# A change to a kernel

A Trainium2 kernel in raw Bass. Each change is traced through the code before it is run; then its result is given, and at the end why.

## The inputs

The reference program's inputs, by name, type and shape:

~~~text
L0_attn_x: float32 [2, 512, 256]
L0_attn_Wq: float32 [256, 256]
L0_attn_bq: float32 [256]
L0_attn_Wk: float32 [256, 256]
L0_attn_bk: float32 [256]
L0_attn_Wv: float32 [256, 256]
L0_attn_bv: float32 [256]
L0_ffn_gate_w: float32 [64, 256]
L0_ffn_w_gate_up: float32 [64, 352, 256]
L0_ffn_w_down: float32 [64, 256, 176]
L0_ffn_ws_gate_up: float32 [704, 256]
L0_ffn_ws_down: float32 [256, 352]
~~~

## The kernel

This version passes the check below. Parts that the changes do not touch are left out, as marked.

~~~python
from contextlib import ExitStack
import concourse.bass as bass
from concourse import mybir
P = 128
T, H = 1024, 256
NC = T // P
E, TOPK, F = 64, 6, 176
FS = 352
HEADS, D = 8, 32
HG = P // D
NG = H // P
SEQ_CHUNKS = 4
ROW = H + E
EXTRA = 2
TILES = E + EXTRA
RING = 16
TILE_BITS = 7
F1 = P
F2 = F - F1
W1C = 2 * 2 * F + H
RESID_ROWS = T + P
Y_BUFS = 4
BIG = 3.0e38
UNCHOSEN = 4096.0
SKIP = 4096
SUM_CHUNKS = 3
C32 = {}
_at = 0
for _n, _w in (("ident", P), ("mask8", 8), ("padrow", 1), ("iota_e", E), ("slot_e", E), ("slot_x", E), ("iota_s", P), ("gc", NG), ("bdmask", P), ("kscale", H), ("qscale", NG * P), ("decay", HEADS * P)):
    C32[_n] = (_at, _at + _w)
    _at += _w
C32W = _at
C32_LATE = C32["gc"][0]
LATE = 4
AHEAD = 8
FIRST_LOADS = 12
WARM_UP = 14
PACE = 3
LOOP_PACE = 2
# ... lines 40 to 45 left out
def build(nc, x, wq, wkv, bq, bkv, gate, sgu, sdn, w1, w2, c32, c16, out):
    f32, f16, i32 = mybir.dt.float32, mybir.dt.float16, mybir.dt.int32
    ALU = mybir.AluOpType
    ACT = mybir.ActivationFunctionType
    AX = mybir.AxisListType.X
    table = nc.dram_tensor("table", [T, ROW], f32, kind="Internal").ap()
    routed = nc.dram_tensor("routed", [(TILES + 1) * P, H], f32, kind="Internal").ap()
    resid = nc.dram_tensor("resid", [RESID_ROWS, H], f32, kind="Internal").ap()
    with ExitStack() as ctx:
        def sb(name, shape, dt=f32):
            return ctx.enter_context(nc.sbuf_tensor(name, shape, dt))
        def sem(name):
            return ctx.enter_context(nc.semaphore(name))
        k32 = sb("k32", [P, C32W])
        k16 = sb("k16", [P, C16W], f16)
        def c_32(n):
            return k32[:, C32[n][0]:C32[n][1]]
        def c_16(n):
            return k16[:, C16[n][0]:C16[n][1]]
        ident = c_32("ident")
        def slab(name, words):
            return sb(name, [P, words])
        def view(s, at, *dims, dt=f32):
            n = 1
            for d in dims:
                n *= d
            v = s[:, at:at + n * mybir.dt.size(dt) // 4]
            if dt != f32:
                v = v.bitcast(dt)
            names = "abcd"[:len(dims)]
            return v.rearrange(f"p ({' '.join(names)}) -> p {' '.join(names)}", **dict(zip(names, dims)))
        tab_slab = slab("tab_slab", NC * ROW)
        tab = view(tab_slab, 0, NC, ROW)
        x_again = view(tab_slab, 0, NC, H)
        x_slab = slab("x_slab", NC * H)
        x_sb = view(x_slab, 0, NC, H)
        qT = view(x_slab, 0, NG, T)
# ... lines 83 to 87 left out
        early_w = slab("early_w", 3 * NG * H)
# ... lines 89 to 91 left out
        bkv_sb = sb("bkv_sb", [P, 2 * H])
        sdn_sb = sb("sdn_sb", [P, 3, H])
        LG = NC * (E + 2)
        NE = NC * E
# ... lines 96 to 101 left out
        digits = slab("digits", AHEAD * ROW)
# ... lines 103 to 109 left out
        state = view(route, 0, 2, NG, P)
        st_t = view(route, 3 * NE, P)
# ... lines 112 to 139 left out
        with nc.sbuf_tensor("w1_ring", [P, RING * W1C], f32) as ring:
            w1_sb = view(ring, 0, RING, W1C)
        with nc.sbuf_tensor("first_slots", [P, FIRST_LOADS * W1C], f32), \
                nc.sbuf_tensor("xn_hi", [P, NG, T], f32) as xn_hi, nc.sbuf_tensor("xn_lo0", [P, T], f32) as xn_lo0:
            pass
        qsT = sb("qsT", [P, NG, T])
        kT = sb("kT", [P, NG, T])
        sact_hi, sact_lo = sb("sact_hi", [P, 3, T]), sb("sact_lo", [P, 3, T])
        sdn_hi = sb("sdn_hi", [P, 3, H])
        pT = sb("pT", [P, 4, HG * P])
        slab("end_of_ring", RING * W1C - 2 * NG * T - 6 * T - 3 * H - 4 * HG * P)
        with nc.sbuf_tensor("first_w2_slots", [P, FIRST_LOADS * H], f32), \
                nc.sbuf_tensor("wkv_lo", [P, NG, 2 * H], f32) as wkv_lo:
            pass
        w2_slab = slab("w2_slab", RING * H)
        w2_sb = view(w2_slab, 0, RING, H)[0:F2]
        ks = view(w2_slab, 0, NC, H)
        stmp = view(w2_slab, NC * H, 2, 512)
        gcol = sb("gcol", [P, AHEAD], i32)
        rows = view(digits, 0, AHEAD, ROW)
        xT_both = sb("xT_both", [P, 4, H])
        xT, xT_lo = xT_both[:, 0:2, :], xT_both[:, 2:4, :]
        wkv_hi = xT_both.rearrange("p (k a) h -> p k (a h)", k=NG)
        sdn_lo = xT_both[:, 0:3, :]
        sg = sb("sg", [P, 2, F])
        act = sb("act", [P, 2, 2 * P])
        aT = sb("aT", [P, 2, 2 * P])
        with nc.sbuf_tensor("xn_lo1", [P, T], f32) as xn_lo1:
            xn_lo = (xn_lo0, xn_lo1)
        y = sb("y", [P, Y_BUFS, H])
        sprod = y.rearrange("p (a b) h -> p a (b h)", a=2)
        kv = sb("kv", [P, NC, 2 * H])
        with nc.sbuf_tensor("one_hots", [P, 24 * NE // 2], f32) as hots:
            lo_hot = view(hots, 0, NC * 8, 16, 8, dt=f16)
            hi_hot = view(hots, 16 * NE // 2, 8, NC, E, dt=f16)
        total = aT
        w_split = slab("w_split", 6 * 4 * F)
        w_hi = view(w_split, 0, 4, 4 * F)
        w_lo = view(w_split, 4 * 4 * F, 2, 4 * F)
        part_sb = [view(w_split, 0, TOPK, H), view(w_split, TOPK * H, TOPK, H), view(early_w, 0, TOPK, H)]
        sgu_sb = sb("sgu_sb", [P, NG, 2 * FS])
        res = sb("res", [P, 2, H])
        banks = ctx.enter_context(nc.psum_tensor("ps", [P, 8, 512], f32))
        ps = [banks[:, b, :] for b in range(8)]
        x_in = [sem(f"x_in{n}") for n in range(4)]
        ident_in = sem("ident_in")
# ... lines 186 to 190 left out
        bias_in = sem("bias_in")
# ... lines 192 to 210 left out
        kv_ps, kv_sb = sem("kv_ps"), sem("kv_sb")
# ... lines 212 to 217 left out
        y_ps, y_sb = sem("y_ps"), sem("y_sb")
        y_out = [sem(f"y_out{b}") for b in range(Y_BUFS)]
        resid_done, zero_row_out, keys_ready = sem("resid_done"), sem("zero_row_out"), sem("keys_ready")
        parts_in = [sem(f"parts_in{n}") for n in range(SUM_CHUNKS)]
        parts_read = sem("parts_read")
# ... lines 223 to 226 left out
        late_in = sem("late_in")
        x_again_in = sem("x_again_in")
        sgu_ps, stmp_sb = sem("sgu_ps"), sem("stmp_sb")
        kvb_ready, qs_ready, ks_ready = sem("kvb_ready"), sem("qs_ready"), sem("ks_ready")
        prod_sb, shi_sb, slo_sb = sem("prod_sb"), sem("shi_sb"), sem("slo_sb")
        sdn_hi_ready, sdn_lo_ready = sem("sdn_hi_ready"), sem("sdn_lo_ready")
        kT_ps, kT_a, kT_v = sem("kT_ps"), sem("kT_a"), sem("kT_v")
        s_ps, p_sb = sem("s_ps"), sem("p_sb")
        o_ps, st_ps, st_sb = sem("o_ps"), sem("st_ps"), sem("st_sb")
        res_sb = sem("res_sb")
        out_done = [sem("out_done0"), sem("out_done1")]
        sp_waited, pool_waited = sem("sp_waited"), sem("pool_waited")
        x_v = x.rearrange("(c p) h -> p c h", p=P)
        out_v = out.rearrange("(c p) h -> p c h", p=P)
        resid_v = resid[0:T, :].rearrange("(c p) h -> p c h", p=P)
        table_v = table.rearrange("(c p) h -> p c h", p=P)
        def rr(ap):
            return ap.bitcast(mybir.dt.float32r)
        def bc(ap, shape):
            return ap.unsqueeze(2).to_broadcast(shape)
        ov_steps = sem("ov_steps")
        LO_POOL = 3
        LISTED = (8, 12)
        def fetched_at(k):
            if k < RING - AHEAD:
                return k
            return k - LATE if RING - AHEAD <= k - LATE < RING + EXTRA - AHEAD else None
        def y_stores(b):
            return 16 * len(range(b, TILES, Y_BUFS))
        block = ctx.enter_context(nc.Block())
        @block.sync
        def _(sp):
# ... lines 259 to 262 left out
            sp.dma_start(wq_sb[:], wq).then_inc(wq_in, 16)
            sp.dma_start(bq_sb[:], bq).then_inc(bias_in, 16)
            sp.dma_start(bkv_sb[:], bkv.partition_broadcast(P)).then_inc(bias_in, 16)
            sp.dma_start(k16[:], c16).then_inc(c16_in, 16)
            sp.dma_start(wkv_sb[:], wkv).then_inc(wkv_in, 16)
            sp.dma_start(k32[:, P:C32_LATE], c32[:, P:C32_LATE]).then_inc(c32_in, 16)
            def load_expert(slot, e):
                sp.dma_start(w1_sb[:, slot, :], w1[e, :, :]).then_inc(w_in[slot], 16)
                sp.dma_start(w2_sb[:, slot, :], w2[e, :, :]).then_inc(w_in[slot], 16)
            for s in range(RING):
                if s == FIRST_LOADS:
# ... lines 274 to 279 left out
            sp.dma_start(resid[T:RESID_ROWS, :], x[0:P, :]).then_inc(resid_done, 16)
            sp.dma_start(routed[TILES * P:(TILES + 1) * P, :], zero[:]).then_inc(zero_row_out, 16)
            def store_tile(t, k, row):
                sp.wait_ge(y_sb, t + 1)
                sp.sem_inc(sp_waited, 1)
                sp.dma_start(row, y[:, k % Y_BUFS, :]).then_inc(y_out[k % Y_BUFS], 16)
            with sp.Fori(0, E // RING - 1) as i:
                for s in range(RING):
                    store_tile(i * RING + s, s, routed[bass.ds((i * RING + s) * P, P), :])
                    sp.wait_ge(w_in[(s - LOOP_PACE) % RING], i * 32 + (64 if s >= LOOP_PACE else 32))
                    e = i * RING + (RING + s)
                    sp.dma_start(w1_sb[:, s, :], w1[bass.ds(e, 1), :, :].rearrange("a p c -> p (a c)"))\
# ... lines 292 to 314 left out
            with sp.If(n_ov > 0):
                with sp.Fori(0, n_ov) as j:
                    sp.wait_ge(y_ps, j + TILES)
                    sp.sem_inc(sp_waited, 1)
                    sp.wait_ge(ov_expert_ready, j + (EXTRA + 1))
# ... lines 320 to 327 left out
            for n in range(2):
                sp.dma_start(x_again[:, 4 * n:4 * n + 4, :], resid_v[:, 4 * n:4 * n + 4, :]).then_inc(x_again_in, 16)
            for c in range(NC):
                sp.wait_ge(res_sb, c + 1)
                sp.dma_start(out_v[:, c, :], res[:, c % 2, :]).then_inc(out_done[c % 2], 16)
            for k in range(2):
                sp.wait_ge(out_done[k], 16 * (NC // 2))
        @block.gpsimd
        def _(pool):
            nc.gpsimd.memset(zero[:], 0.0).then_inc(zero_ready, 1)
            nc.gpsimd.memset(silu_try[:], 0.0).then_inc(silu_zero, 1)
            nc.gpsimd.memset(act[:], 0.0).then_inc(act_zero, 1)
            pool.wait_ge(xn_ready, NC)
            pool.dma_start(table_v[:, :, 0:H], tab[:, :, 0:H]).then_inc(table_out, 16)
            G = nc.gpsimd
            for k in range(NG):
                pool.wait_ge(xhi_ready, k + 1)
                G.tensor_tensor(rr(xn_lo[k][:]), xnT[:, k, :], xn_hi[:, k, :], ALU.subtract).then_inc(xlo_ready, 1)
            pool.wait_ge(wkv_hi_ready, 1)
            G.tensor_tensor(rr(wkv_lo[:]), wkv_sb[:], wkv_hi, ALU.subtract).then_inc(wkv_lo_ready, 1)
            pool.wait_ge(chosen_ready, 1)
            pool.wait_ge(ex_ready, NC)
# ... lines 350 to 364 left out
            def gather(r):
                pool.indirect_dma_start(
                    out=rows[:, r, :], out_offset=None, in_=table,
                    in_offset=bass.IndirectOffsetOnAxis(ap=gcol[:, r:r + 1], axis=0),
                    bounds_check=T - 1, oob_is_err=False).then_inc(rows_in[r], 16)
            def gather_parts(c):
                if c >= SUM_CHUNKS:
                    pool.wait_ge(parts_read, c - SUM_CHUNKS + 1)
                for k in range(TOPK):
                    pool.indirect_dma_start(
                        out=part_sb[c % SUM_CHUNKS][:, k, :], out_offset=None, in_=routed,
                        in_offset=bass.IndirectOffsetOnAxis(ap=key_idx[:, c * 8 + k:c * 8 + k + 1], axis=0),
                        bounds_check=TILES * P, oob_is_err=False).then_inc(parts_in[c % SUM_CHUNKS], 16)
            pool.wait_ge(gcol_ready, 1)
            for r in range(AHEAD):
                gather(r)
            def fetch(t, k):
                pool.wait_ge(gcol_ready, t + 2)
                pool.sem_inc(pool_waited, 1)
                gather(k % AHEAD)
            fetch(0, 0)
            with pool.Fori(0, E // RING - 1) as i:
                for k in range(1, RING + 1):
                    fetch(i * RING + k, k)
            for k in range(1, RING + EXTRA + 1):
                if fetched_at(k) is not None:
                    fetch(E - RING + fetched_at(k), fetched_at(k))
            pool.wait_ge(ov_ready, 1)
            n_ov = pool.value_load(ov_n[0:1, 0:1], min_val=0, max_val=E - 1)
            with pool.If(n_ov > 0):
                with pool.Fori(0, n_ov) as j:
                    pool.wait_ge(ov_idx_ready, j + 1)
                    pool.sem_inc(pool_waited, 1)
                    pool.indirect_dma_start(
                        out=rows[:, 0, :], out_offset=None, in_=table,
                        in_offset=bass.IndirectOffsetOnAxis(ap=ov_idx[:, 0:1], axis=0),
                        bounds_check=T - 1, oob_is_err=False).then_inc(ov_rows_in, 16)
                    pool.wait_ge(y_sb, j + (TILES + 1))
                    pool.wait_ge(resid_done, j * 16 + 32)
                    pool.sem_inc(pool_waited, 1)
                    pool.indirect_dma_start(
                        out=resid, out_offset=bass.IndirectOffsetOnAxis(ap=ov_idx[:, 1:2], axis=0),
                        in_=y[:, 0, :], in_offset=None, compute_op=ALU.add).then_inc(resid_done, 16)
            pool.wait_ge(y_ps, n_ov + TILES)
            pool.sem_inc(pool_waited, 1)
            pool.wait_ge(sdn_hi_ready, 2)
            G.tensor_tensor(rr(sdn_lo[:, 0:2, :]), sdn_sb[:, 0:2, :], sdn_hi[:, 0:2, :], ALU.subtract)\
                .then_inc(sdn_lo_ready, 1)
            last = FS - 2 * P
            G.tensor_tensor(rr(sdn_lo[0:last, 2, :]), sdn_sb[0:last, 2, :], sdn_hi[0:last, 2, :], ALU.subtract)\
                .then_inc(sdn_lo_ready, 1)
            def low_product(n):
                rows_n = P if n % 3 < 2 else last
                cols = slice((n // 3) * 512, (n // 3 + 1) * 512)
                pool.wait_ge(shi_sb, n + 1)
                G.tensor_tensor(rr(sact_lo[0:rows_n, n % 3, cols]), sprod[0:rows_n, n % 2, :],
                                sact_hi[0:rows_n, n % 3, cols], ALU.subtract).then_inc(slo_sb, 1)
            low_product(0)
            pool.wait_ge(keys_ready, 1)
            pool.wait_ge(zero_row_out, 16)
            for b in range(Y_BUFS):
                pool.wait_ge(y_out[b], y_stores(b))
            for n in range(1, 6):
                low_product(n)
                if n < 4:
                    gather_parts(n - 1)
            for c in range(3, NC):
                gather_parts(c)
        @block.scalar
        def _(act_e):
            act_e.wait_ge(var_ready, 1)
            nc.scalar.activation(rs[:, 1, :], rs[:, 0, :], ACT.Sqrt).then_inc(std_ready, 1)
            for n in range(2):
                act_e.wait_ge(xnT_ps, n + 1)
                nc.scalar.copy(xnT[:, 0, n * 512:(n + 1) * 512], ps[n][:]).then_inc(xnT_a, 1)
            for k, ready in enumerate((xnT_a, xnT_v)):
                act_e.wait_ge(ready, 2)
                nc.scalar.copy(rr(xn_hi[:, k, :]), xnT[:, k, :]).then_inc(xhi_ready, 1)
            act_e.wait_ge(wkv_in, 16)
            nc.scalar.copy(rr(wkv_hi), wkv_sb[:]).then_inc(wkv_hi_ready, 1)
            act_e.wait_ge(shifted_ready, 1)
            for c in range(NC):
                nc.scalar.activation(ex[:, c, :], lg[:, c, 0:E], ACT.Exp, bias=neg_max[:, c:c + 1],
                                     accum_out=sm[:, 0, c:c + 1]).then_inc(ex_ready, 1)
            act_e.wait_ge(bias_in, 32)
            for n in range(4):
                if n == 2:
# ... lines 452 to 460 left out
            def split_w(i, k):
                t = i * RING + k
                act_e.wait_ge(w_in[k % RING], i * 32 + 32 * (k // RING + 1))
                if not (isinstance(t, int) and t < 4):
                    act_e.wait_ge(gu_ps, t - 3)
                nc.scalar.copy(rr(w_hi[:, k % 4, :]), w1_sb[:, k % RING, 0:4 * F]).then_inc(whi_sb, 1)
            def evac_xT(t, k):
                act_e.wait_ge(xT_ps, t + 1)
                if not (isinstance(t, int) and t < 2):
                    act_e.wait_ge(gu_ps, t - 1)
                nc.scalar.copy(rr(xT[:, k % 2, :]), ps[k % 2][:, 0:H]).then_inc(xT_sb, 1)
            def silu(t, k):
                act_e.wait_ge(gu_ps, t + 1)
                if not (isinstance(t, int) and t < 2):
                    act_e.wait_ge(act_sb, t - 1)
                nc.scalar.activation(sg[:, k % 2, :], ps[2 + k % 2][:, 0:F], ACT.Silu).then_inc(sg_sb, 1)
            def evac_aT(t, k):
                act_e.wait_ge(aT_ps, t + 1)
                if not (isinstance(t, int) and t < 2):
                    act_e.wait_ge(y_ps, t - 1)
                nc.scalar.copy(aT[:, k % 2, :], ps[4 + k % 2][:, 0:2 * P]).then_inc(aT_sb, 1)
            def evac_y(t, k, first):
                act_e.wait_ge(y_ps, t + 1)
                if not first:
                    act_e.wait_ge(y_out[k % Y_BUFS], (t - k) * (16 // Y_BUFS) + 16 * (k // Y_BUFS))
                nc.scalar.copy(y[:, k % Y_BUFS, :], ps[6 + k % 2][:, 0:H]).then_inc(y_sb, 1)
            for c in range(NC):
                act_e.wait_ge(kv_ps, c + 1)
                nc.scalar.copy(kv[:, c, :], ps[c % 4][:]).then_inc(kv_sb, 1)
                if c == NC - 3:
                    act_e.wait_ge(diag_ps, 1)
# ... lines 492 to 497 left out
            def expert_act(i, k, ahead=3):
                t = i * RING + k
                if not (isinstance(t, int) and t < 2):
                    evac_y(t - 2, k - 2, isinstance(t, int) and t < 6)
                if ahead >= 3:
                    split_w(i, k + 3)
                if ahead >= 1:
                    silu(t + 1, k + 1)
                if ahead >= 2:
                    evac_xT(t + 2, k)
                evac_aT(t, k)
# ... lines 509 to 519 left out
            with act_e.If(n_ov > 0):
                with act_e.Fori(0, n_ov) as j:
                    act_e.wait_ge(ov_w_in, j * 32 + 32)
                    nc.scalar.copy(rr(w_hi[:, 0, :]), w1_sb[:, 0, 0:4 * F]).then_inc(whi_sb, 1)
                    act_e.wait_ge(xT_ps, j + (TILES + 1))
                    nc.scalar.copy(rr(xT[:, 0, :]), ps[0][:, 0:H]).then_inc(xT_sb, 1)
                    act_e.wait_ge(gu_ps, j + (TILES + 1))
                    nc.scalar.activation(sg[:, 0, :], ps[2][:, 0:F], ACT.Silu).then_inc(sg_sb, 1)
# ... lines 528 to 538 left out
            def high_product(n):
                rows_n = P if n % 3 < 2 else last
                act_e.wait_ge(prod_sb, n + 1)
                nc.scalar.copy(rr(sact_hi[0:rows_n, n % 3, (n // 3) * 512:(n // 3 + 1) * 512]),
                               sprod[0:rows_n, n % 2, :]).then_inc(shi_sb, 1)
# ... lines 544 to 558 left out
        def _(dve):
            step = [0]
            def link(ins):
                step[0] += 1
                ins.then_inc(dve_step, 1)
                dve.wait_ge(dve_step, step[0])
            V = nc.vector
# ... lines 566 to 629 left out
            def indices(lst, tmp, g_out):
                link(V.tensor_scalar(tmp, lst, 0.0, float(SKIP + 1), ALU.is_equal, ALU.mult))
                return V.scalar_tensor_tensor(g_out, lst, -1.0, tmp, ALU.add, ALU.add)
# ... lines 633 to 643 left out
            def gate_up(t, k, comb):
                dve.wait_ge(sg_sb, t + 1)
                if not (isinstance(t, int) and t < 2):
                    dve.wait_ge(aT_ps, t - 1)
                V.scalar_tensor_tensor(act[:, k % 2, 0:F], ps[2 + k % 2][:, F:2 * F], comb, sg[:, k % 2, :],
                                       ALU.mult, ALU.mult).then_inc(act_sb, 1)
            def w_low(t, k):
                dve.wait_ge(whi_sb, t + 1)
                if not (isinstance(t, int) and t < 2):
                    dve.wait_ge(gu_ps, t - 1)
                V.tensor_tensor(rr(w_lo[:, k % 2, :]), w1_sb[:, k % RING, 0:4 * F], w_hi[:, k % 4, :],
                                ALU.subtract).then_inc(wlo_sb, 1)
            def x_low(t, k):
                dve.wait_ge(xT_sb, t + 1)
                V.tensor_tensor(rr(xT_lo[:, k % 2, :]), ps[k % 2][:, 0:H], xT[:, k % 2, :], ALU.subtract)\
                    .then_inc(xlo_sb, 1)
            def extra_expert(n, chained):
                chained(V.tensor_scalar(ov_one[:, n, :], ov[:, 1, :], ov_j[:], None, ALU.is_gt))
                chained(V.scalar_tensor_tensor(ov_one[:, n, :], ov[:, 2, :], ov_j[:], ov_one[:, n, :],
                                               ALU.is_le, ALU.mult))
                chained(V.tensor_tensor(ov[:, 3, :], ov_one[:, n, :], c_32("iota_e"), ALU.mult))
                chained(V.tensor_reduce(ov_s[:, 0:1], ov[:, 3, :], AX, ALU.add))
                V.tensor_copy(ov_e[:, n:n + 1], ov_s[0:1, 0:1]).then_inc(ov_expert_ready, 1)
            def extra_base(n, chained):
                chained(V.tensor_tensor(ov[:, 3, :], ov_one[:, n, :], ov[:, 2, :], ALU.mult))
                chained(V.tensor_reduce(ov_s[:, 1:2], ov[:, 3, :], AX, ALU.add))
                chained(V.scalar_tensor_tensor(ov_first[:, n:n + 1], ov_s[:, 1:2], float(-P), ov_base[:],
                                               ALU.mult, ALU.add))
                V.tensor_scalar(ov_j[:], ov_j[:], 1.0, None, ALU.add)
                chained(V.tensor_scalar(ov_base[:], ov_base[:], float(P), None, ALU.add))
            def extra_select(n, chained):
                chained(V.tensor_tensor(ov_sel[:], rank_f[:].rearrange("p (c e) -> p c e", e=E),
                                        ov_one[:, n, :].unsqueeze(1).to_broadcast([P, NC, E]), ALU.mult))
            def extra_place(n, chained):
                chained(V.tensor_reduce(ov_rank[:], ov_sel[:], AX, ALU.add))
                chained(V.tensor_scalar(ov_adj[:], ov_rank[:], ov_first[:, n:n + 1], None, ALU.subtract))
            def hot_half(n):
                part, shape = slice(n * (NC // 2), (n + 1) * (NC // 2)), [P, NC // 2, P]
                return V.tensor_tensor(ov_hot[:, part, :], c_32("iota_s").unsqueeze(1).to_broadcast(shape),
                                       bc(ov_adj[:, part], shape), ALU.is_equal)
            def extra_hot(n, chained):
                hot_half(0)
            def extra_hot_rest(n, chained):
                hot_half(1).then_inc(ov_hot_ready, 1)
            def extra_weight(r, n, chained):
                chained(V.tensor_tensor(ov_comb[:], rows[:, r, H:ROW], ov_one[:, n, :], ALU.mult))
                chained(V.tensor_reduce(ov_s[:, 4:5], ov_comb[:], AX, ALU.add))
            def extra_indices(n, bank):
                dve.wait_ge(ov_list_ps, n + 1)
                lst = bank[:, H:H + 1]
                link(indices(lst, ov_t[:, 0:1], gidx[:, E + n:E + n + 1]))
            def key_tiles(n, chained):
                chained(V.scalar_tensor_tensor(key_move[:], ov[:, 2, :], float(P), c_32("slot_x"), ALU.mult,
                                               ALU.subtract))
                chained(V.scalar_tensor_tensor(key[:], rank_f[:].rearrange("p (c e) -> p c e", e=E), P - UNCHOSEN,
                                               key_move[:].unsqueeze(1).to_broadcast([P, NC, E]), ALU.is_ge, ALU.mult))
            def key_experts(n, chained):
                chained(V.tensor_tensor(key[:], key[:], c_32("slot_e").unsqueeze(1).to_broadcast([P, NC, E]), ALU.add))
            def key_ranks(n, chained):
                chained(V.tensor_tensor(key[:], key[:], rank_f[:].rearrange("p (c e) -> p c e", e=E), ALU.add))
            def key_chosen(n, chained):
                chained(V.tensor_tensor(key[:], key[:], chosen[:], ALU.mult))
            def key_rows(n, chained):
                for c in range(NC):
                    ins = V.max(key_top[:, c, :], key[:, c, :])
                chained(ins)
                V.tensor_scalar(key_idx[:], key_top[:].rearrange("p c k -> p (c k)"), -1.0, float(TILES * P),
                                ALU.add, ALU.min)\
                    .then_inc(keys_ready, 1)
# ... lines 713 to 718 left out
            x_low(1, 1)
            def expert_dve(t, k, first=False, last=False):
                ahead = not (last and k >= RING + EXTRA - 2)
                if ahead:
# ... lines 723 to 758 left out
            def ov_body(j):
                count = [0]
                def olink(ins):
                    count[0] += 1
                    ins.then_inc(ov_steps, 1)
                    dve.wait_ge(ov_steps, j * OV_LINKS + count[0])
                for piece in pieces:
                    piece(0, olink)
                dve.wait_ge(ov_list_ps, j + (EXTRA + 1))
                lst = ps[7][:, H:H + 1]
                V.tensor_scalar(ov_t[:, 0:1], lst, 0.0, float(SKIP + 1), ALU.is_equal, ALU.mult)
                olink(V.tensor_scalar(ov_t[:, 1:2], lst, 0.0, c_32("padrow"), ALU.is_equal, ALU.mult))
                dve.wait_ge(resid_done, j * 16 + 32)
                V.scalar_tensor_tensor(ov_idx[:, 0:1], lst, -1.0, ov_t[:, 0:1], ALU.add, ALU.add)
                V.scalar_tensor_tensor(ov_idx[:, 1:2], lst, -1.0, ov_t[:, 1:2], ALU.add, ALU.add)\
                    .then_inc(ov_idx_ready, 1)
                dve.wait_ge(ov_rows_in, j * 16 + 16)
                extra_weight(0, 0, olink)
                w_low(j + TILES, 0)
                x_low(j + TILES, 0)
                dve.wait_ge(sg_sb, j + (TILES + 1))
                V.scalar_tensor_tensor(act[:, 0, 0:F], ps[2][:, F:2 * F], ov_s[:, 4:5], sg[:, 0, :],
                                       ALU.mult, ALU.mult).then_inc(act_sb, 1)
                assert count[0] == OV_LINKS, count
            OV_LINKS = 14
            with dve.If(n_ov > 0):
                with dve.Fori(0, n_ov) as j:
                    ov_body(j)
            dve.wait_ge(late_in, 32)
            def bias_kv(c):
                V.tensor_tensor(kv[:, c, :], kv[:, c, :], bkv_sb[:], ALU.add).then_inc(kvb_ready, 1)
            dve.wait_ge(kv_sb, NC)
            dve.wait_ge(q_sb, 4)
            dve.wait_ge(y_ps, n_ov + TILES)
            extra = [lambda c=c: bias_kv(c) for c in range(NC)]
            for f in extra[0:4]:
                f()
            for n in range(6):
                rows_n = P if n % 3 < 2 else FS - 2 * P
                dve.wait_ge(stmp_sb, n + 1)
                if n == 0:
                    dve.wait_ge(resid_done, n_ov * 16 + 32)
                    for b in range(Y_BUFS):
                        dve.wait_ge(y_out[b], y_stores(b))
                if n >= 2:
                    dve.wait_ge(slo_sb, n - 1)
                V.tensor_tensor(sprod[0:rows_n, n % 2, :], ps[(n % 2) * 2 + 1][0:rows_n, :], stmp[0:rows_n, n % 2, :],
                                ALU.mult).then_inc(prod_sb, 1)
                if n < 2:
                    for f in extra[4 + 2 * n:6 + 2 * n]:
                        f()
                    if n == 1:
                        dve.wait_ge(kvb_ready, NC)
                        for c in range(NC):
                            V.tensor_tensor(ks[:, c, :], kv[:, c, 0:H], c_32("kscale"), ALU.mult).then_inc(ks_ready, 1)
                elif n in (3, 4):
                    half = n - 3
                    dve.wait_ge(kT_ps, half + 1)
                    V.tensor_copy(kT[:, 1, half * 512:(half + 1) * 512], ps[6 + half][:]).then_inc(kT_v, 1)
                elif n == 2:
                    for g in range(NG):
                        V.tensor_tensor(qsT[:, g, :].rearrange("p (c i) -> p c i", i=P),
                                        qT[:, g, :].rearrange("p (c i) -> p c i", i=P),
                                        c_32("qscale")[:, g * P:(g + 1) * P].unsqueeze(1).to_broadcast([P, NC, P]),
                                        ALU.mult).then_inc(qs_ready, 1)
            def sum_parts(c):
                slot = c % SUM_CHUNKS
                dve.wait_ge(parts_in[slot], 16 * TOPK * (c // SUM_CHUNKS + 1))
                link(V.tensor_reduce(total[:, c % 2, :],
                                     part_sb[slot].rearrange("p k h -> p h k"),
                                     AX, ALU.add))
                if c == 0:
                    dve.wait_ge(x_again_in, 32)
                V.tensor_tensor(total[:, c % 2, :], total[:, c % 2, :], x_again[:, c, :], ALU.add)\
                    .then_inc(parts_read, 1)
            def finish(c):
                dve.wait_ge(parts_read, c + 1)
                dve.wait_ge(o_ps, 2 * (c + 1))
                if c >= 2:
                    dve.wait_ge(out_done[c % 2], 16 * (c // 2))
                V.tensor_tensor(res[:, c % 2, :], ps[4 + c % 2][:, 0:H], total[:, c % 2, :],
                                ALU.add).then_inc(res_sb, 1)
            n_state = 0
            for c in range(NC):
                dve.wait_ge(s_ps, c + 1)
                for g in range(NG):
                    u = 2 * c + g
                    if u >= 4:
                        dve.wait_ge(o_ps, u - 3)
                    V.tensor_tensor(pT[:, u % 4, :].rearrange("p (h i) -> p h i", i=P),
                                    banks[:, 0:HG, g * P:(g + 1) * P],
                                    c_32("decay")[:, g * HG * P:(g + 1) * HG * P].rearrange("p (h i) -> p h i", i=P),
                                    ALU.mult).then_inc(p_sb, 1)
                if c >= 1:
                    sum_parts(c - 1)
                    finish(c - 1)
                m = c % SEQ_CHUNKS
                if m == SEQ_CHUNKS - 1:
                    continue
                for g in range(NG):
                    n_state += 1
                    dve.wait_ge(st_ps, n_state)
                    if m == 0:
                        V.tensor_tensor(state[:, 0, g, :], ps[6 + n_state % 2][:, 0:P], c_32("bdmask"), ALU.mult)\
                            .then_inc(st_sb, 1)
                    else:
                        dve.wait_ge(st_sb, n_state - 1)
                        link(V.tensor_tensor(st_t[:], ps[6 + n_state % 2][:, 0:P], c_32("bdmask"), ALU.mult))
                        V.scalar_tensor_tensor(state[:, m % 2, g, :], state[:, (m - 1) % 2, g, :],
                                               c_32("gc")[:, g:g + 1], st_t[:], ALU.mult, ALU.add).then_inc(st_sb, 1)
            sum_parts(NC - 1)
            finish(NC - 1)
        @block.tensor
        def _(pe):
            mm = nc.tensor.matmul
            pe.wait_ge(zero_ready, 1)
            for _ in range(WARM_UP):
                mm(ps[7][:, 0:H], zero[:, 0:P], zero[:], start=True, stop=True)
# ... lines 877 to 893 left out
            def q_unit(m):
                g, n = m // 2, m % 2
                if m >= 2:
                    pe.wait_ge(q_sb, m - 1)
                for k in range(NG):
                    ins = mm(ps[m % 2][:], wq_sb[:, k, g * P:(g + 1) * P], xnT[:, k, n * 512:(n + 1) * 512],
                             start=(k == 0), stop=(k == NG - 1))
                ins.then_inc(q_ps, 1)
# ... lines 902 to 918 left out
            def kv_chunk(c):
                if c >= 4:
                    pe.wait_ge(kv_sb, c - 3)
                part = slice(c * P, (c + 1) * P)
                for k in range(NG):
                    passes = ((xn_hi[:, k, part], wkv_hi), (xn_lo[k][:, part], wkv_hi), (xn_hi[:, k, part], wkv_lo))
                    for n, (a, b) in enumerate(passes):
                        ins = mm(ps[c % 4][:], rr(a), rr(b[:, k, :]), start=(k == 0 and n == 0),
                                 stop=(k == NG - 1 and n == 2))
                ins.then_inc(kv_ps, 1)
# ... lines 929 to 944 left out
            def trans_x(t, k, rows_sem, rows_val, r):
                pe.wait_ge(rows_sem, rows_val)
                if not (isinstance(t, int) and t < 2):
                    pe.wait_ge(xlo_sb, t - 1)
                for h in range(NG):
                    ins = nc.tensor.transpose(ps[k % 2][:, h * P:(h + 1) * P], rows[:, r, h * P:(h + 1) * P], ident)
                ins.then_inc(xT_ps, 1)
            def gate_up(t, k, slot, w_sem, w_val):
                pe.wait_ge(w_sem, w_val)
                if not (isinstance(t, int) and t < 2):
# ... lines 955 to 965 left out
            def trans_act(t, k):
                pe.wait_ge(act_sb, t + 1)
                if not (isinstance(t, int) and t < 2):
                    pe.wait_ge(aT_sb, t - 1)
                for h in range(2):
                    ins = nc.tensor.transpose(ps[4 + k % 2][:, h * P:(h + 1) * P],
                                              act[:, k % 2, h * P:(h + 1) * P], ident)
                ins.then_inc(aT_ps, 1)
            def token_list(bank):
                for c in range(NC):
                    ins = mm(bank[:, H:H + 1], ov_hot[:, c, :], k16[:, C16["tokc"][0] + c:C16["tokc"][0] + c + 1],
                             start=(c == 0), stop=(c == NC - 1))
                ins.then_inc(ov_list_ps, 1)
            def down(t, k, slot, listed=None):
                if not (isinstance(t, int) and t < 2):
                    pe.wait_ge(y_sb, t - 1)
                if listed is not None:
                    pe.wait_ge(ov_hot_ready, listed + 1)
                    token_list(ps[6 + k % 2])
                pe.wait_ge(aT_sb, t + 1)
                mm(ps[6 + k % 2][:, 0:H], aT[:, k % 2, 0:P], w1_sb[:, slot, 4 * F:W1C], start=True, stop=False)
                mm(ps[6 + k % 2][:, 0:H], aT[0:F2, k % 2, P:2 * P], w2_sb[0:F2, slot, :],
                   start=False, stop=True).then_inc(y_ps, 1)
# ... lines 989 to 993 left out
            def expert_pe(i, k, ahead=2, first=False, listed=None):
                t = i * RING + k
                if ahead >= 1:
                    k1 = k + 1
                    gate_up(t + 1, k1, k1 % RING, w_in[k1 % RING], i * 32 + 32 * (k1 // RING + 1))
                if ahead >= 2:
                    k2 = k + 2
                    trans_x(t + 2, k2, rows_in[k2 % AHEAD], i * (16 * (RING // AHEAD)) + 16 * (k2 // AHEAD + 1),
                            k2 % AHEAD)
                trans_act(t, k)
                if not first:
                    down(t - 1, k - 1, (k - 1) % RING, listed)
# ... lines 1006 to 1048 left out
            def scores(c):
                if c >= 1:
                    pe.wait_ge(p_sb, 2 * c)
                for g in range(NG):
                    at = g * P
                    for h in range(HG):
                        rows_h = slice(h * D, (h + 1) * D)
                        ins = mm(ps[h][:, at:at + P], kT[rows_h, g, c * P:(c + 1) * P],
                                 qT[rows_h, g, c * P:(c + 1) * P], start=True, stop=True)
                ins.then_inc(s_ps, 1)
# ... lines 1059 to 1100 left out
def _constants():
# ... lines 1102 to 1109 left out
    a["iota_e"] = np.tile(np.arange(E), (P, 1))
    a["slot_e"] = np.tile(np.arange(E) * P + UNCHOSEN + 1, (P, 1))
    a["slot_x"] = np.tile((np.arange(E) - (E - 1)) * P, (P, 1))
    a["iota_s"] = np.tile(np.arange(P), (P, 1))
# ... lines 1114 to 1130 left out
def kernel(**inputs):
# ... lines 1132 to 1135 left out
    def halves(w):
        return np.ascontiguousarray(w.reshape(NG, P, -1).transpose(1, 0, 2))
# ... lines 1138 to 1155 left out
    args = [nc.dram_tensor(f"in_{n}", a.shape, mybir.dt.from_np(a.dtype), kind="ExternalInput").ap()
            for n, a in arrays.items()]
    out = nc.dram_tensor("out", (T, H), mybir.dt.float32, kind="ExternalOutput").ap()
# ... lines 1159 to 1162 left out
~~~

## The check

Each version is built for the chip and then run in the instruction-level simulator with its race detector on. The run must end, and the outputs must be finite and agree with the reference within bounds. A version can fail by a data race, a semaphore race, a deadlock, NaN or inf, wrong values, a read of memory that it has not written, or a refusal by the build. The simulator fills memory that was never written with NaN and refuses most reads of bytes that still belong to an earlier tile.

## Change 1, to the kernel above

~~~diff
--- before.py
+++ after.py
@@ -20,10 +20,11 @@
 W1C = 2 * 2 * F + H
 RESID_ROWS = T + P
 Y_BUFS = 4
+KS_SLOT = 2
 BIG = 3.0e38
 UNCHOSEN = 4096.0
 SKIP = 4096
-SUM_CHUNKS = 3
+SUM_CHUNKS = 5
 C32 = {}
 _at = 0
 for _n, _w in (("ident", P), ("mask8", 8), ("padrow", 1), ("iota_e", E), ("slot_e", E), ("slot_x", E), ("iota_s", P), ("gc", NG), ("bdmask", P), ("kscale", H), ("qscale", NG * P), ("decay", HEADS * P)):
@@ -147,14 +148,14 @@
         sact_hi, sact_lo = sb("sact_hi", [P, 3, T]), sb("sact_lo", [P, 3, T])
         sdn_hi = sb("sdn_hi", [P, 3, H])
         pT = sb("pT", [P, 4, HG * P])
-        slab("end_of_ring", RING * W1C - 2 * NG * T - 6 * T - 3 * H - 4 * HG * P)
+        end_of_ring = slab("end_of_ring", RING * W1C - 2 * NG * T - 6 * T - 3 * H - 4 * HG * P)
         with nc.sbuf_tensor("first_w2_slots", [P, FIRST_LOADS * H], f32), \
                 nc.sbuf_tensor("wkv_lo", [P, NG, 2 * H], f32) as wkv_lo:
             pass
         w2_slab = slab("w2_slab", RING * H)
         w2_sb = view(w2_slab, 0, RING, H)[0:F2]
-        ks = view(w2_slab, 0, NC, H)
-        stmp = view(w2_slab, NC * H, 2, 512)
+        ks = view(w2_slab, KS_SLOT * H, NC, H)
+        stmp = view(w2_slab, (KS_SLOT + NC) * H, 2, 512)
         gcol = sb("gcol", [P, AHEAD], i32)
         rows = view(digits, 0, AHEAD, ROW)
         xT_both = sb("xT_both", [P, 4, H])
@@ -162,8 +163,11 @@
         wkv_hi = xT_both.rearrange("p (k a) h -> p k (a h)", k=NG)
         sdn_lo = xT_both[:, 0:3, :]
         sg = sb("sg", [P, 2, F])
-        act = sb("act", [P, 2, 2 * P])
-        aT = sb("aT", [P, 2, 2 * P])
+        act_slab = slab("act_slab", 8 * P)
+        act = view(act_slab, 0, 2, 2 * P)
+        aT = view(act_slab, 4 * P, 2, 2 * P)
+        half_sum = view(act_slab, 0, TOPK // 2, H)
+        total = view(act_slab, TOPK // 2 * H, H)
         with nc.sbuf_tensor("xn_lo1", [P, T], f32) as xn_lo1:
             xn_lo = (xn_lo0, xn_lo1)
         y = sb("y", [P, Y_BUFS, H])
@@ -172,11 +176,11 @@
         with nc.sbuf_tensor("one_hots", [P, 24 * NE // 2], f32) as hots:
             lo_hot = view(hots, 0, NC * 8, 16, 8, dt=f16)
             hi_hot = view(hots, 16 * NE // 2, 8, NC, E, dt=f16)
-        total = aT
         w_split = slab("w_split", 6 * 4 * F)
         w_hi = view(w_split, 0, 4, 4 * F)
         w_lo = view(w_split, 4 * 4 * F, 2, 4 * F)
-        part_sb = [view(w_split, 0, TOPK, H), view(w_split, TOPK * H, TOPK, H), view(early_w, 0, TOPK, H)]
+        part_sb = [view(early_w, 0, TOPK, H), view(w_split, 0, TOPK, H), view(w_split, TOPK * H, TOPK, H),
+                   view(end_of_ring, 0, TOPK, H), view(digits, 0, TOPK, H)]
         sgu_sb = sb("sgu_sb", [P, NG, 2 * FS])
         res = sb("res", [P, 2, H])
         banks = ctx.enter_context(nc.psum_tensor("ps", [P, 8, 512], f32))
@@ -233,7 +237,7 @@
         kT_ps, kT_a, kT_v = sem("kT_ps"), sem("kT_a"), sem("kT_v")
         s_ps, p_sb = sem("s_ps"), sem("p_sb")
         o_ps, st_ps, st_sb = sem("o_ps"), sem("st_ps"), sem("st_sb")
-        res_sb = sem("res_sb")
+        total_ready, x_sum, res_sb, last_in = sem("total_ready"), sem("x_sum"), sem("res_sb"), sem("last_in")
         out_done = [sem("out_done0"), sem("out_done1")]
         sp_waited, pool_waited = sem("sp_waited"), sem("pool_waited")
         x_v = x.rearrange("(c p) h -> p c h", p=P)
@@ -374,7 +378,8 @@
                     pool.indirect_dma_start(
                         out=part_sb[c % SUM_CHUNKS][:, k, :], out_offset=None, in_=routed,
                         in_offset=bass.IndirectOffsetOnAxis(ap=key_idx[:, c * 8 + k:c * 8 + k + 1], axis=0),
-                        bounds_check=TILES * P, oob_is_err=False).then_inc(parts_in[c % SUM_CHUNKS], 16)
+                        bounds_check=TILES * P, oob_is_err=False)\
+                        .then_inc(last_in if (c, k) == (NC - 1, TOPK - 1) else parts_in[c % SUM_CHUNKS], 16)
             pool.wait_ge(gcol_ready, 1)
             for r in range(AHEAD):
                 gather(r)
@@ -389,6 +394,15 @@
             for k in range(1, RING + EXTRA + 1):
                 if fetched_at(k) is not None:
                     fetch(E - RING + fetched_at(k), fetched_at(k))
+            pool.wait_ge(kv_sb, NC)
+            pool.wait_ge(bias_in, 32)
+            for c in range(NC):
+                G.tensor_tensor(kv[:, c, :], kv[:, c, :], bkv_sb[:], ALU.add).then_inc(kvb_ready, 1)
+            pool.wait_ge(late_in, 32)
+            pool.wait_ge(kvb_ready, NC)
+            for c in range(NC):
+                pool.wait_ge(y_ps, E - RING + KS_SLOT + c + 1)
+                G.tensor_tensor(ks[:, c, :], kv[:, c, 0:H], c_32("kscale"), ALU.mult).then_inc(ks_ready, 1)
             pool.wait_ge(ov_ready, 1)
             n_ov = pool.value_load(ov_n[0:1, 0:1], min_val=0, max_val=E - 1)
             with pool.If(n_ov > 0):
@@ -413,22 +427,11 @@
             last = FS - 2 * P
             G.tensor_tensor(rr(sdn_lo[0:last, 2, :]), sdn_sb[0:last, 2, :], sdn_hi[0:last, 2, :], ALU.subtract)\
                 .then_inc(sdn_lo_ready, 1)
-            def low_product(n):
-                rows_n = P if n % 3 < 2 else last
-                cols = slice((n // 3) * 512, (n // 3 + 1) * 512)
-                pool.wait_ge(shi_sb, n + 1)
-                G.tensor_tensor(rr(sact_lo[0:rows_n, n % 3, cols]), sprod[0:rows_n, n % 2, :],
-                                sact_hi[0:rows_n, n % 3, cols], ALU.subtract).then_inc(slo_sb, 1)
-            low_product(0)
             pool.wait_ge(keys_ready, 1)
             pool.wait_ge(zero_row_out, 16)
             for b in range(Y_BUFS):
                 pool.wait_ge(y_out[b], y_stores(b))
-            for n in range(1, 6):
-                low_product(n)
-                if n < 4:
-                    gather_parts(n - 1)
-            for c in range(3, NC):
+            for c in range(NC):
                 gather_parts(c)
         @block.scalar
         def _(act_e):
@@ -785,16 +788,57 @@
                 with dve.Fori(0, n_ov) as j:
                     ov_body(j)
             dve.wait_ge(late_in, 32)
-            def bias_kv(c):
-                V.tensor_tensor(kv[:, c, :], kv[:, c, :], bkv_sb[:], ALU.add).then_inc(kvb_ready, 1)
-            dve.wait_ge(kv_sb, NC)
+            last = FS - 2 * P
+            def low_product(n):
+                rows_n = P if n % 3 < 2 else last
+                cols = slice((n // 3) * 512, (n // 3 + 1) * 512)
+                dve.wait_ge(shi_sb, n + 1)
+                V.tensor_tensor(rr(sact_lo[0:rows_n, n % 3, cols]), sprod[0:rows_n, n % 2, :],
+                                sact_hi[0:rows_n, n % 3, cols], ALU.subtract).then_inc(slo_sb, 1)
+            def scale_q(g):
+                V.tensor_tensor(qsT[:, g, :].rearrange("p (c i) -> p c i", i=P),
+                                qT[:, g, :].rearrange("p (c i) -> p c i", i=P),
+                                c_32("qscale")[:, g * P:(g + 1) * P].unsqueeze(1).to_broadcast([P, NC, P]),
+                                ALU.mult).then_inc(qs_ready, 1)
+            def sum_parts(c):
+                slot = c % SUM_CHUNKS
+                dve.wait_ge(parts_in[slot], 16 * TOPK * (c // SUM_CHUNKS + 1))
+                if c >= 1:
+                    dve.wait_ge(total_ready, c)
+                V.tensor_tensor(half_sum[:], part_sb[slot][:, 0:TOPK // 2, :], part_sb[slot][:, TOPK // 2:TOPK, :],
+                                ALU.add).then_inc(parts_read, 1)
+                dve.wait_ge(parts_read, c + 1)
+                link(V.tensor_tensor(half_sum[:, 0, :], half_sum[:, 0, :], half_sum[:, 1, :], ALU.add))
+                V.tensor_tensor(total[:], half_sum[:, 0, :], half_sum[:, 2, :], ALU.add).then_inc(total_ready, 1)
+                if c == 0:
+                    dve.wait_ge(x_again_in, 32)
+                dve.wait_ge(total_ready, c + 1)
+                V.tensor_tensor(x_again[:, c, :], total[:], x_again[:, c, :], ALU.add).then_inc(x_sum, 1)
+            def finish(c):
+                dve.wait_ge(o_ps, 2 * (c + 1))
+                dve.wait_ge(x_sum, c + 1)
+                if c >= 2:
+                    dve.wait_ge(out_done[c % 2], 16 * (c // 2))
+                V.tensor_tensor(res[:, c % 2, :], ps[4 + c % 2][:, 0:H], x_again[:, c, :], ALU.add).then_inc(res_sb, 1)
+            def sum_last():
+                c, part = NC - 1, part_sb[(NC - 1) % SUM_CHUNKS]
+                dve.wait_ge(o_ps, 2 * NC)
+                V.tensor_tensor(x_again[:, c, :], ps[4 + c % 2][:, 0:H], x_again[:, c, :], ALU.add).then_inc(x_sum, 1)
+                dve.wait_ge(parts_in[c % SUM_CHUNKS], 16 * (TOPK + TOPK - 1))
+                dve.wait_ge(total_ready, c)
+                link(V.tensor_tensor(half_sum[:, 0:2, :], part[:, 0:2, :], part[:, 2:4, :], ALU.add))
+                link(V.tensor_tensor(half_sum[:, 0, :], half_sum[:, 0, :], half_sum[:, 1, :], ALU.add))
+                link(V.tensor_tensor(total[:], half_sum[:, 0, :], part[:, 4, :], ALU.add))
+                dve.wait_ge(x_sum, c + 1)
+                link(V.tensor_tensor(x_again[:, c, :], total[:], x_again[:, c, :], ALU.add))
+                dve.wait_ge(last_in, 16)
+                dve.wait_ge(out_done[c % 2], 16 * (c // 2))
+                V.tensor_tensor(res[:, c % 2, :], x_again[:, c, :], part[:, 5, :], ALU.add).then_inc(res_sb, 1)
             dve.wait_ge(q_sb, 4)
             dve.wait_ge(y_ps, n_ov + TILES)
-            extra = [lambda c=c: bias_kv(c) for c in range(NC)]
-            for f in extra[0:4]:
-                f()
+            scale_q(0)
             for n in range(6):
-                rows_n = P if n % 3 < 2 else FS - 2 * P
+                rows_n = P if n % 3 < 2 else last
                 dve.wait_ge(stmp_sb, n + 1)
                 if n == 0:
                     dve.wait_ge(resid_done, n_ov * 16 + 32)
@@ -804,40 +848,18 @@
                     dve.wait_ge(slo_sb, n - 1)
                 V.tensor_tensor(sprod[0:rows_n, n % 2, :], ps[(n % 2) * 2 + 1][0:rows_n, :], stmp[0:rows_n, n % 2, :],
                                 ALU.mult).then_inc(prod_sb, 1)
-                if n < 2:
-                    for f in extra[4 + 2 * n:6 + 2 * n]:
-                        f()
-                    if n == 1:
-                        dve.wait_ge(kvb_ready, NC)
-                        for c in range(NC):
-                            V.tensor_tensor(ks[:, c, :], kv[:, c, 0:H], c_32("kscale"), ALU.mult).then_inc(ks_ready, 1)
-                elif n in (3, 4):
+                if n == 0:
+                    scale_q(1)
+                else:
+                    low_product(n - 1)
+                if n in (3, 4):
                     half = n - 3
                     dve.wait_ge(kT_ps, half + 1)
                     V.tensor_copy(kT[:, 1, half * 512:(half + 1) * 512], ps[6 + half][:]).then_inc(kT_v, 1)
-                elif n == 2:
-                    for g in range(NG):
-                        V.tensor_tensor(qsT[:, g, :].rearrange("p (c i) -> p c i", i=P),
-                                        qT[:, g, :].rearrange("p (c i) -> p c i", i=P),
-                                        c_32("qscale")[:, g * P:(g + 1) * P].unsqueeze(1).to_broadcast([P, NC, P]),
-                                        ALU.mult).then_inc(qs_ready, 1)
-            def sum_parts(c):
-                slot = c % SUM_CHUNKS
-                dve.wait_ge(parts_in[slot], 16 * TOPK * (c // SUM_CHUNKS + 1))
-                link(V.tensor_reduce(total[:, c % 2, :],
-                                     part_sb[slot].rearrange("p k h -> p h k"),
-                                     AX, ALU.add))
-                if c == 0:
-                    dve.wait_ge(x_again_in, 32)
-                V.tensor_tensor(total[:, c % 2, :], total[:, c % 2, :], x_again[:, c, :], ALU.add)\
-                    .then_inc(parts_read, 1)
-            def finish(c):
-                dve.wait_ge(parts_read, c + 1)
-                dve.wait_ge(o_ps, 2 * (c + 1))
-                if c >= 2:
-                    dve.wait_ge(out_done[c % 2], 16 * (c // 2))
-                V.tensor_tensor(res[:, c % 2, :], ps[4 + c % 2][:, 0:H], total[:, c % 2, :],
-                                ALU.add).then_inc(res_sb, 1)
+                if n == 3:
+                    sum_parts(0)
+            low_product(5)
+            sum_parts(1)
             n_state = 0
             for c in range(NC):
                 dve.wait_ge(s_ps, c + 1)
@@ -850,24 +872,27 @@
                                     c_32("decay")[:, g * HG * P:(g + 1) * HG * P].rearrange("p (h i) -> p h i", i=P),
                                     ALU.mult).then_inc(p_sb, 1)
                 if c >= 1:
-                    sum_parts(c - 1)
+                    if c == NC - 2:
+                        sum_parts(c - 1)
                     finish(c - 1)
                 m = c % SEQ_CHUNKS
-                if m == SEQ_CHUNKS - 1:
-                    continue
-                for g in range(NG):
-                    n_state += 1
-                    dve.wait_ge(st_ps, n_state)
-                    if m == 0:
-                        V.tensor_tensor(state[:, 0, g, :], ps[6 + n_state % 2][:, 0:P], c_32("bdmask"), ALU.mult)\
-                            .then_inc(st_sb, 1)
-                    else:
-                        dve.wait_ge(st_sb, n_state - 1)
-                        link(V.tensor_tensor(st_t[:], ps[6 + n_state % 2][:, 0:P], c_32("bdmask"), ALU.mult))
-                        V.scalar_tensor_tensor(state[:, m % 2, g, :], state[:, (m - 1) % 2, g, :],
-                                               c_32("gc")[:, g:g + 1], st_t[:], ALU.mult, ALU.add).then_inc(st_sb, 1)
-            sum_parts(NC - 1)
-            finish(NC - 1)
+                if m < SEQ_CHUNKS - 1:
+                    for g in range(NG):
+                        n_state += 1
+                        dve.wait_ge(st_ps, n_state)
+                        if m == 0:
+                            V.tensor_tensor(state[:, 0, g, :], ps[6 + n_state % 2][:, 0:P], c_32("bdmask"), ALU.mult)\
+                                .then_inc(st_sb, 1)
+                        else:
+                            dve.wait_ge(st_sb, n_state - 1)
+                            link(V.tensor_tensor(st_t[:], ps[6 + n_state % 2][:, 0:P], c_32("bdmask"), ALU.mult))
+                            V.scalar_tensor_tensor(state[:, m % 2, g, :], state[:, (m - 1) % 2, g, :],
+                                                   c_32("gc")[:, g:g + 1], st_t[:], ALU.mult, ALU.add).then_inc(st_sb, 1)
+                if c in (1, 2, 4):
+                    sum_parts({1: 2, 2: 3, 4: 4}[c])
+            sum_parts(NC - 2)
+            finish(NC - 2)
+            sum_last()
         @block.tensor
         def _(pe):
             mm = nc.tensor.matmul
~~~

### Trace

1. The hunks in order.
 - Constants: `KS_SLOT = 2`, and `SUM_CHUNKS` goes from 3 to 5.
 - `end_of_ring` gets a name. `ks` moves to w2 slots 2..9 and `stmp` to slots 10..13.
 - `act` and `aT` become views of `act_slab`; `half_sum` and `total` overlay it.
 - `part_sb` has five buffers: `early_w`, two in `w_split`, `end_of_ring`, `digits`.
 - New semaphores are `total_ready`, `x_sum` and `last_in`.
 - Pool: the last gather increments `last_in`. The kv bias and `ks` arrive on Pool, and `low_product` leaves it.
 - DVE: `low_product`, `scale_q`, rewritten `sum_parts` and `finish`, new `sum_last`.
 - DVE loop: a new placement of the sums and a new ending.

2. Sizes of the views. `W1C` is 4·176+256 = 960. `end_of_ring` holds 15360−4096−6144−768−2048 = 2304 words, and a part buffer needs 6·256 = 1536. `digits` has 8·320 = 2560 words and `early_w` has 3·2·256 = 1536. `w_split` has 4224 words for two parts of 3072 together. `act_slab` has 1024 words: `half_sum` is 0..767 and `total` is 768..1023. `stmp` ends at word (2+8)·256+1024 = 3584 of 4096. Everything fits, and the two former tensors of 512 words each make the same 1024.

3. Does Pool write `ks` over live w2 weights? Chunk c goes to slot 2+c, whose last expert is tile 48+2+c. `down` increments `y_ps` to t+1 = 51+c. The wait is `y_ps, E - RING + KS_SLOT + c + 1` = 51+c. The first trip waits for 51 and the last for 58, slot 9. By slot numbering the extra tiles k = 16, 17 take slots 0 and 1, and the overflow code shows slot 0 in `w1_sb[:, 0, 0:4 * F]`. The wait closes the question.

4. Can these Pool waits starve the tiles? The preceding fetches cover k = 1..7, and k = 12, 13 through `fetched_at` give 8 and 9. The last is 48+9 = 57, which gathers tile 65. Every row gather up to tile 65 is issued before the wait for `y_ps` 58, so those rows need nothing later from Pool. The issue of `late_in` is in lines left out. Its move ahead of the overflow section cannot be settled from the print.

5. kv bias and scaling. `kv_sb` reaches 8 from ScalarE, and `bias_in` reaches 32 from two DMAs. The adds raise `kvb_ready` to 8, and Pool waits for that before `ks` reads `kv`. The Trainium skill warns that consecutive Pool instructions are no barrier between the Q7 cores; here the semaphore wait stands between them. All operands are SBUF, legal for Pool.

6. The gathers. They come after `pool.wait_ge(y_ps, n_ov + TILES)`. The printed matmuls reading `w1_sb` for `down`, the row transposes and the act transposes all precede that count on TensorE. DVE reads of `rows` for an overflow weight precede `act_sb`, which precedes that `down`. So `digits`, `w_split` and `end_of_ring` are free of their printed users. For c = 5, 6, 7 the wait is `parts_read` 1, 2, 3, and each of those increments sits on the add that reads the whole six-row slot. That closes the reuse.

7. `low_product` on DVE. At n = 1 it runs `low_product(0)` and waits for `shi_sb` 1, which follows `prod_sb` 1. At n = 2 the product waits for `slo_sb` 1, already issued at n = 1. At n = 5 it waits for `slo_sb` 4, issued as `low_product(3)` at n = 4. `low_product(5)` follows the loop and needs `prod_sb` 6. No self-cycle exists here. ScalarE's ordering around `high_product` is left out.

8. `sum_parts` arithmetic. The first add gives p0+p3, p1+p4, p2+p5, and `parts_read` c+1 guards the next read. The linked add joins the first two, the third joins into `total`, and `total_ready` c+1 guards its read. The next call waits for `total_ready` c before rewriting `half_sum`. `total` is rewritten only after a linked DVE instruction issued after its reader has completed on the FIFO queue. Each read-after-write has a semaphore, which the Trainium skill requires because the DRAIN alone does not make it safe. The values are right.

9. The last chunk. Slot 7 % 5 = 2 receives six increments for c = 2 and five for c = 7. The wait is 16·(6+5) = 176, and the sixth row has `last_in` 16. That count agrees.

10. The count of `x_sum` against `finish`. Only `sum_parts` and `sum_last` increment it. Calls by position:
 - SGU loop n = 3: `sum_parts(0)`, x_sum 1. After `low_product(5)`: `sum_parts(1)`, 2.
 - c = 1: `finish(0)` needs 1; then `sum_parts(2)`, 3.
 - c = 2: `finish(1)` needs 2; then `sum_parts(3)`, 4.
 - c = 3: `finish(2)` needs 3.
 - c = 4: `finish(3)` needs 4; then `sum_parts(4)`, 5.
 - c = 5: `finish(4)` needs 5.
 - c = 6 = NC−2: `sum_parts(5)`, 6; `finish(5)` needs 6.
 - c = 7: the condition `c == NC - 2` is false, so `finish(6)` comes with no sum before it. It executes `dve.wait_ge(x_sum, c + 1)` with 7, while the value is 6.

11. Does anything else raise `x_sum` to 7? The seventh increment is in `sum_parts(NC - 2)`, which stands after the loop on the same DVE stream, behind the blocked wait. The semaphore name is new in this diff, so no unchanged left-out line can increment it. The loop header remains `for c in range(NC):` with NC = 8, and `if c >= 1:` has no upper bound. The wait is therefore never met, whatever the other engines do.

12. Consequences of that stop. `res_sb` stays at 6, so SP waits for 7 in its output loop and the kernel does not end. The ending also calls `finish(NC - 2)` a second time, which would give `res_sb` nine increments, but that is never reached.

13. Weighing. The wait for `x_sum` 7 is certain on every schedule. The remaining uncertain points are the place of `late_in` and the left-out users of `early_w` and `act` in the SGU stage. The first could only be another hang. The second could be an earlier race, but no printed line shows one. The forecast is a hang in DVE's iteration c = 7.

Verdict before the run: it deadlocks (chance of passing: 3 in 100).

### Result

The version deadlocked.

~~~text
DeadlockException: Deadlock detected!
simulate(): machine quiescent with 5 timeline(s) still parked — deadlock:
  Core 0: DVE waits for an instruction of its own.
  The program has branches, so an instruction said to be still to come may never run.
  Core 0: DVE is stuck at I-2903 (EventSemaphore, just before kernel.py:822): x_sum (Sem225) is 6 and must be >= 7. DVE I-2913 (TensorTensor, kernel.py:816) would add 1, but comes 6 instructions after this wait, on the same engine; 1 more instruction would add to it.
  Core 0: PE is stuck at I-4467 (EventSemaphore, just after kernel.py:1123): barrier_Pool_Activation_PE_DVE_SP_release (Sem97) is 0 and must be >= 1. PL I-4474 (EventSemaphore) would add 4, but comes 1 instruction after I-4473, where PL is stuck.
  Core 0: PL is stuck at I-4473 (EventSemaphore, just after kernel.py:378): barrier_Pool_Activation_PE_DVE_SP_gather (Sem96) is 2 and must be >= 4. SP I-4470 (Drain, just after kernel.py:336) would add 1, but comes 4 instructions after I-680, where SP is stuck; 1 more instruction would add to it.
  Core 0: SP is stuck at I-680 (DMACopy, kernel.py:336): res_sb (Sem226) is 6 and must be >= 7. DVE I-2904 (TensorTensor, kernel.py:822) would add 1, but comes 1 instruction after I-2903, where DVE is stuck; 2 more instructions would add to it.
  Core 0: ACT is stuck at I-4465 (EventSemaphore, just after kernel.py:545): barrier_Pool_Activation_PE_DVE_SP_release (Sem97) is 0 and must be >= 1. PL I-4474 (EventSemaphore) would add 4, but comes 1 instruction after I-4473, where PL is stuck.
~~~

## Trying a fix

Steps 10 and 11 found it: `x_sum` at 6 against 7 is `finish(6)` at c = 7, and the later increments belong to `sum_parts(NC - 2)` and `sum_last`. `finish(NC - 2)` already stands after the loop, so the loop must leave it out, which also removes step 12's duplicate.

~~~diff
--- before.py
+++ after.py
@@ -872,5 +872,5 @@
                                     c_32("decay")[:, g * HG * P:(g + 1) * HG * P].rearrange("p (h i) -> p h i", i=P),
                                     ALU.mult).then_inc(p_sb, 1)
-                if c >= 1:
+                if 1 <= c < NC - 1:
                     if c == NC - 2:
                         sum_parts(c - 1)
~~~

After the loop `sum_parts(6)` brings `x_sum` to 7, `finish(6)` brings `res_sb` to 7, and `sum_last` brings them to 8 and 8. Chunk 7 leaves bank 5, whose chunk 5 is finished at c = 6, so a wait of PE for that bank needs only `res_sb` 6. The left-out PE waits and a race or wrong value in the ending, never reached before, remain as risks; the stopped run reported none earlier. Chance of passing: 88 in 100.

The patched version passed the check.

The run confirms the count: the version ends, with `finish(6)` once, after `sum_parts(6)`; it was not run on a chip. The patch cures the fault and gives up no part of the change. "must leave it out" is too strong: adding trip 6, for chunk 6, to the `(1, 2, 4)` placement and its dict, and dropping the trailing pair, would do (not run). "needs only `res_sb` 6" guesses at left-out PE waits.

## Why change 1 failed

The rule comes from the code, and the message confirms it: a semaphore wait is met only by increments issued before it on its own queue or made by another engine. Before the change, `sum_parts(c - 1)` stood directly before `finish(c - 1)` on each trip from c = 1, and the last pair followed the loop, so each consumer had its producer ahead of it on the same stream.

A chip would hang too (not run): the wait cannot be satisfied on any schedule, and the Trainium skill's page on debugging hangs names unsatisfiable semaphore waits as a cause.

The trace in hindsight. Steps 10 and 11 decided it, and they hold.

Step 4 (`late_in`), step 7 (the order around `high_product`) and step 13 (users of `early_w` and `act`) rested on left-out lines. The patched version touches none of those lines and passed, so they cause no hang or race that the check sees.

To carry over. When a software-pipelined loop is re-timed so that a producer call is placed by selected trip numbers while its consumer still runs on every trip, list the calls in stream order with the semaphore value at each, through the last trip and the code after the loop. Check too that each consumer call occurs exactly once.
